# A change to a kernel

A Trainium2 kernel in Tile. Each change is traced through the code before it is run; then its result is given, and at the end why.

## The inputs

From the reference program:

~~~python
kernel_name = 'mk_seq_preln_d1_jaxref_r4_f49497'
_drawn_inputs = setup_inputs
def setup_inputs(seed: int=0):
    np.random.seed(seed)
    _w = jnp.asarray
    def _L0_attn_setup():
        import jax, jax.numpy as jnp
        import numpy as np
        D_MODEL = 512
        GN_EPS = 1e-05
        key = jax.random.key(seed)
        ks = jax.random.split(key, 6)
        B, T, D = (4, 512, D_MODEL)
        s = 1.0 / np.sqrt(D)
        return {'x': jax.random.normal(ks[0], (B, T, D), dtype=jnp.float32), 'Wr': jax.random.normal(ks[1], (D, D), dtype=jnp.float32) * s, 'Wk': jax.random.normal(ks[2], (D, D), dtype=jnp.float32) * s, 'Wv': jax.random.normal(ks[3], (D, D), dtype=jnp.float32) * s, 'Wo': jax.random.normal(ks[4], (D, D), dtype=jnp.float32) * s, 'decay': jnp.ones((D,), dtype=jnp.float32) * 0.99, 'gn_weight': jnp.ones((D,), dtype=jnp.float32), 'gn_bias': jnp.zeros((D,), dtype=jnp.float32)}
    _L0_attn_in = _L0_attn_setup()
    def _L0_ffn_setup():
        import jax, jax.numpy as jnp
        import numpy as np
        E = 64
        K = 4
        H = 512
        I = 384
        C = 64
        B, S = (1, 512)
        key = jax.random.key(seed)
        ks = jax.random.split(key, 8)
        sh = 1.0 / np.sqrt(H).astype(np.float32)
        si = 1.0 / np.sqrt(I).astype(np.float32)
        return {'x': jax.random.normal(ks[0], (B, S, H), jnp.float32), 'w_router': jax.random.normal(ks[1], (E, H), jnp.float32) * sh, 'w_gate': jax.random.normal(ks[2], (E, H, I), jnp.float32) * sh, 'w_up': jax.random.normal(ks[3], (E, H, I), jnp.float32) * sh, 'w_down': jax.random.normal(ks[4], (E, I, H), jnp.float32) * si, 'w_sh_gate': jax.random.normal(ks[5], (H, I), jnp.float32) * sh, 'w_sh_up': jax.random.normal(ks[6], (H, I), jnp.float32) * sh, 'w_sh_down': jax.random.normal(ks[7], (I, H), jnp.float32) * si}
    _L0_ffn_in = _L0_ffn_setup()
    _d = {'L0_attn_x': _L0_attn_in['x'], 'L0_attn_Wr': _L0_attn_in['Wr'], 'L0_attn_Wk': _L0_attn_in['Wk'], 'L0_attn_Wv': _L0_attn_in['Wv'], 'L0_attn_Wo': _L0_attn_in['Wo'], 'L0_attn_decay': _L0_attn_in['decay'], 'L0_attn_gn_weight': _L0_attn_in['gn_weight'], 'L0_attn_gn_bias': _L0_attn_in['gn_bias'], 'L0_ffn_w_router': _L0_ffn_in['w_router'], 'L0_ffn_w_gate': _L0_ffn_in['w_gate'], 'L0_ffn_w_up': _L0_ffn_in['w_up'], 'L0_ffn_w_down': _L0_ffn_in['w_down'], 'L0_ffn_w_sh_gate': _L0_ffn_in['w_sh_gate'], 'L0_ffn_w_sh_up': _L0_ffn_in['w_sh_up'], 'L0_ffn_w_sh_down': _L0_ffn_in['w_sh_down']}
    _x0 = _d['L0_attn_x']
    _d['L0_attn_x'] = jax.random.normal(jax.random.fold_in(jax.random.key(seed), 1), (2, 1024, 512), dtype=_x0.dtype)
    del _x0
    return _d
def setup_inputs(seed=0):
    import zlib
    import numpy as np
    out = dict(_drawn_inputs(seed))
    spreads = {'L0_attn_decay': (0.9900000095367432, 0.2),
     'L0_attn_gn_weight': (1.0, 0.2),
     'L0_attn_gn_bias': (0.0, 0.1)}
    factors = {}
    for name, (base, spread) in spreads.items():
        noise = np.random.default_rng([zlib.crc32(name.encode()), seed]).standard_normal(out[name].shape)
        drawn = base * np.exp(spread * noise) if base else spread * noise
        out[name] = jnp.asarray(drawn.astype(out[name].dtype))
    for name, factor in factors.items():
        out[name] = (out[name] * factor).astype(out[name].dtype)
    return out
~~~

## The kernel

This version passes the check below. Parts that the changes do not touch are left out, as marked.

~~~python
import math
from contextlib import ExitStack
import concourse.bass as bass
import concourse.tile as tile
from concourse import mybir
from concourse.masks import make_identity, make_upper_triangular
from concourse._compat import with_exitstack
F32 = mybir.dt.float32
F32R = mybir.dt.float32r
BF16 = mybir.dt.bfloat16
I32 = mybir.dt.int32
U32 = mybir.dt.uint32
AF = mybir.ActivationFunctionType
ALU = mybir.AluOpType
AX = mybir.AxisListType
PSUM = bass.MemoryType.PSUM
# ... lines 17 to 25 left out
P = 128
B, T = 2, 1024
N, D, E, I = B * T, 512, 64, 384
K = 4
C = 64
KC = D // P
IC = I // P
G = 512
NT = N // P
NG = N // G
TG = G // P
GB = T // G
TB = T // P
ND = NT // 2
NP = E // 2
SPARE = 2 * C
# ... lines 42 to 45 left out
EARLY = 13
# ... lines 47 to 54 left out
DUE_R0 = 120.0
DUE_R1, STEP_R1 = 300.0, 8.0
DUE_PAIR, STEP_PAIR = 122.0, 14.0
DUE_SHARED, STEP_SHARED = 320.0, 11.0
# ... lines 59 to 65 left out
        self.engine, self.cost, self.run, self.needs, self.take, self.give = engine, cost, run, needs, take, give
        self.after, self.due, self.dma, self.pace = after, due, dma, pace
# ... lines 68 to 83 left out
    def add(self, name, engine, cost, run, needs=(), after=(), take=None, give=(), due=math.inf, dma=0, pace=False):
# ... lines 85 to 87 left out
        give = give if isinstance(give, list) else [give] if give else []
        for key in give:
# ... lines 90 to 125 left out
        for key, pool in s.take.items():
# ... lines 127 to 131 left out
        for key in s.give:
# ... lines 133 to 196 left out
):
    nc = tc.nc
    PE, DVE, ACT, POOL, SP = "PE", "DVE", "ACT", "POOL", "SP"
    NB, NQ, NHOT, NAR = 12, 4, 2, 2
    plan = Plan(
# ... lines 202 to 229 left out
    const = ctx.enter_context(tc.tile_pool(name="const", bufs=1))
    dram = ctx.enter_context(tc.tile_pool(name="dram", bufs=1, space=DRAM))
    psum = ctx.enter_context(tc.tile_pool(name="psum", bufs=1, space=PSUM, reuse_waits="tile"))
    work = ctx.enter_context(tc.tile_pool(name="work", bufs=1, reuse_waits="tile"))
    late = tc.alloc_tile_pool(name="late", bufs=1, side="right", reuse_waits="tile")
    xn_d = dram.tile([SPARE + N, D], F32, name="xn_d")
    def mm_tile(key, name):
        return psum.tile([P, 512], F32, tag=plan.tag[key], name=name)
    def tr_tile(key, name):
        return psum.tile([P, 4, P], F32, tag=plan.tag[key], name=name)
    def b_tile(key, name, shape=(P, D), dtype=F32):
        return work.tile(list(shape), dtype, tag=plan.tag[key], name=name)
    table = psum.tile([P, 512], F32, name="table")
    ident = const.tile([P, P], F32, name="ident")
    make_identity(nc, ident)
# ... lines 245 to 248 left out
    zero = const.tile([P, 1], F32, name="zero")
    nc.vector.memset(zero, 0.0)
    before = const.tile([P, P], BF16, name="before")
    ones_bf = const.tile([P, P], BF16, name="ones_bf")
    iota_e = const.tile([P, E], F32, name="iota_e")
# ... lines 254 to 261 stand in the diff
    gw = const.tile([P, KC], F32, name="gw")
    gb = const.tile([P, KC], F32, name="gb")
    dd = const.tile([P, KC], F32, name="dd")
    xn2T = {}
    for g in range(GB):
        xn2T[g] = const.tile([P, KC, G], F32, name=f"xn2T_{g}")
    def mm3(ps, lh, ll, rh, rl, first, last):
        nc.tensor.matmul(ps, lh, rh, start=first, stop=False)
        nc.tensor.matmul(ps, lh, rl, start=False, stop=False)
        nc.tensor.matmul(ps, ll, rh, start=False, stop=last)
    def step(name, engine, cost, run, *needs, **kw):
        plan.add(name, engine, cost, run, needs, **kw)
    def in_parts(name, engine, cost, parts, run, *needs, part_needs=None, after=(), take=None, give=None, due=math.inf):
        names = [f"{name}/{n}" for n in range(parts - 1)] + [name]
        for n in range(parts):
            step(
                names[n], engine, cost / parts, lambda n=n: run(n), *needs, *(part_needs(n) if part_needs else ()),
                after=[names[n - 1]] if n else after, take={} if n else take, give=give if n == parts - 1 else None, due=due,
            )
    def in_turn(name, engine, runs, *needs, take=None, give=None, due=math.inf):
        names = [f"{name}/{n}" for n in range(len(runs) - 1)] + [name]
        for n, (cost, run) in enumerate(runs):
            step(
                names[n], engine, cost, run, *([names[n - 1]] if n else needs), take={} if n else take,
                give=give if n == len(runs) - 1 else None, due=due,
            )
    def rows_of(t):
        return slice(SPARE + t * P, SPARE + (t + 1) * P)
    xts = {}
    def load_x(t):
        xts[t] = b_tile(("x", t), f"x_{t}")
        nc.sync.dma_start(xts[t], x[t * P : (t + 1) * P, :])
    stages = {}
    def load_w(c, n):
        if n == 0:
            if c % 2 == 0:
                stages["w", c // 2] = late.tile([P, 2, 3, NW], F32, tag=plan.tag["W", c // 2], name=f"stage_w_{c}")
        nc.sync.dma_start(stages["w", c // 2][:, c % 2, n, :], w_kvr[c, :, n, :])
    def split_hi(c, n):
        if n == 0:
            w_hl[c] = work.tile([P, 2, 3, NW], F32R, tag=plan.tag["w", c], name=f"w_hl_{c}")
        src = stages["w", c // 2][:, c % 2, n, :]
        nc.scalar.copy(w_hl[c][:, 0, n, :], src)
    def split_lo(c, n):
        src = stages["w", c // 2][:, c % 2, n, :]
        nc.gpsimd.tensor_tensor(w_hl[c][:, 1, n, :], src, w_hl[c][:, 0, n, :].bitcast(F32), ALU.subtract)
# ... lines 308 to 312 left out
    for c in range(KC):
        for n in range(3):
# ... lines 315 to 318 left out
            step(
                f"hi.{c}.{n}", ACT, 0.52, lambda c=c, n=n: split_hi(c, n), f"w.{c}.{n}",
                after=[f"hi.{c}.{n - 1}"] if n else (), take={("w", c): f"w{c}"} if n == 0 else {},
            )
            step(f"lo.{c}.{n}", POOL, 1.225, lambda c=c, n=n: split_lo(c, n), f"hi.{c}.{n}", give=("W", c // 2))
# ... lines 324 to 331 left out
    def iotas():
        any_iota = dict(allow_small_or_imprecise_dtypes=True)
        consts["before_f"] = b_tile("before_f", "before_f", (P, P))
        make_upper_triangular(nc, consts["before_f"], val=1.0, diag=False)
        nc.gpsimd.iota(iota_e, [[1, E]], base=0, channel_multiplier=0, **any_iota)
        nc.gpsimd.iota(tok_1, [[P, NT]], base=1, channel_multiplier=1, **any_iota)
        nc.gpsimd.iota(to_spare, [[0, 1]], base=1 - SPARE, channel_multiplier=1, **any_iota)
        nc.gpsimd.iota(from_last[:, :E], [[-1, E]], base=E - 1, channel_multiplier=0, **any_iota)
        nc.gpsimd.iota(from_last[:, E:], [[0, 1]], base=E - 1, channel_multiplier=-1, **any_iota)
    def more_constants():
# ... lines 342 to 352 stand in the diff
    vec = nc.vector
    decays = [
        lambda: vec.tensor_scalar(z, dec, -1.0, 80.0, ALU.mult, ALU.min),
        lambda: vec.tensor_scalar(z, z, -80.0, None, ALU.max),
        lambda: vec.tensor_scalar(n_i, z, 1.0 / math.log(2.0), None, ALU.mult),
# ... lines 358 to 360 left out
        lambda: vec.tensor_scalar(pow2, n_f, 127.0, float(1 << 23), ALU.add, ALU.mult),
# ... lines 362 to 393 left out
        tr = trs[t] = tr_tile(("tr_a", t), "tr_a")
# ... lines 395 to 408 left out
    def add_norm(t):
# ... lines 410 to 423 left out
        step(
            f"nl.{t}", DVE, 0.6, lambda: norm_lo(t), f"nh.{t}", give=("tr_a", t),
            due=DUE_N1 + STEP_N1 * (t - TB) if t >= TB else math.inf,
# ... lines 427 to 500 left out
        of = f"{g}.{c}"
# ... lines 502 to 537 left out
        key = (group, b)
# ... lines 539 to 547 left out
    orders = [[(g, c) for g in range(GB) for c in range(KC)], STATES_1]
# ... lines 549 to 587 left out
        give=["Wo"] + [("gbc", c) for c in range(KC)],
# ... lines 589 to 603 left out
    def group_norm(b):
# ... lines 605 to 611 left out
        def mean():
            q["ps"] = tr_tile(("gn", b, 0), "ps_gn")[:, 0, 0:1]
# ... lines 614 to 619 left out
        def var():
            q["ps"] = tr_tile(("gn", b, 1), "ps_gn")[:, 0, 0:1]
# ... lines 622 to 628 left out
        def row():
            row = late.tile([P, D], F32, name=f"gn_row_{b}", tag="gn_row")
# ... lines 631 to 633 left out
        step(f"gm.{b}", PE, 0.1, mean, f"ga.{b}", "consts", take={("gn", b, 0): "tr"})
        in_turn(f"gd.{b}", DVE, deviation, f"gm.{b}", give=("gn", b, 0))
        step(f"gv.{b}", PE, 0.1, var, f"gd.{b}", take={("gn", b, 1): "tr"})
        step(f"ge.{b}", DVE, 0.07, plus_eps, f"gv.{b}", give=("gn", b, 1))
        step(f"gp.{b}", POOL, 0.46, power, f"ge.{b}")
        step(f"gs.{b}", DVE, 0.07, shift, f"gp.{b}")
        step(
            f"gr.{b}", DVE, 0.66, row, f"gs.{b}", "rbc", "rwc",
            *([f"row.{d}.{i}" for d in range(ND // 2) for i in range(2)] if b else []),
# ... lines 643 to 649 stand in the diff
    def out_load(d, i):
        t = 2 * d + i
        x2s[t] = b_tile(("x2", t), f"x2_{t}")
        nc.sync.dma_start(x2s[t], x[t * P : (t + 1) * P, :])
    def add_duo(d, due):
        ts = (2 * d, 2 * d + 1)
        b = d // (ND // B)
# ... lines 657 to 659 left out
        def sm(name, shape, dtype=F32):
            q[name] = small(plan.tag[SET], name, shape, dtype)
            return q[name]
        def o(i, c):
            cols = slice((n + i) * P, (n + i + 1) * P)
            if c == 0:
                q["po", i] = mm_tile(("po", d, i), "ps_o")
            mm3(
                q["po", i],
# ... lines 669 to 677 left out
        def add(i):
            if i == 0:
                sm("sum", [2])
            xt = x2s[ts[i]]
            nc.vector.scalar_tensor_tensor(
                xt, q["po", i], gn[b][0], xt, ALU.mult, ALU.add, accum_out=q["sum"][:, i : i + 1]
# ... lines 684 to 709 left out
            tr = q["tr", i] = tr_tile(("tr_b", ts[i]), "tr_b")
            for c in range(KC):
                nc.tensor.transpose(tr[:, c, :], q["xn", i][:, c * P : (c + 1) * P], ident)
        def turned(i):
            if d == ND // 2 and i == 0:
                both = work.tile([P, GB, KC, G], F32, tag=plan.tag["xn2T"], name="xn2T_late")
# ... lines 716 to 736 left out
        def top():
# ... lines 738 to 744 left out
            nc.vector.tensor_tensor(
                sm("s", [2, K]), top[:, :, :K], top[:, :, 0:1].to_broadcast([P, 2, K]), ALU.subtract
            )
            nc.vector.tensor_copy(sm("idx_f", [2, K]), idx[:, :, :K])
        def sigmoid():
            nc.scalar.activation(q["s"], q["s"], AF.Sigmoid)
        def hot():
            q["hot"] = const.tile([P, 2, K, E], BF16, tag=plan.tag["hot", d], name="hot")
            nc.vector.tensor_tensor(
                q["hot"].rearrange("p i k e -> p (i k) e"),
                (perm if b else iota_e).unsqueeze(1).to_broadcast([P, 2 * K, E]),
                q["idx_f"].rearrange("p i k -> p (i k)").unsqueeze(2).to_broadcast([P, 2 * K, E]),
                ALU.is_equal,
            )
        def mask():
            half = const.tile([P, 2, K // 2, E], BF16, tag="half", name="half")
            nc.vector.tensor_tensor(half, q["hot"][:, :, : K // 2], q["hot"][:, :, K // 2 :], ALU.add)
            nc.vector.tensor_tensor(sm("mask", [2, E], BF16), half[:, :, 0], half[:, :, 1], ALU.add)
        odds = [
            lambda: nc.vector.tensor_scalar(sm("w", [2, K]), q["s"], -1.0, 1.0, ALU.mult, ALU.add),
            lambda: nc.vector.reciprocal(q["w"], q["w"]),
            lambda: nc.vector.tensor_tensor(q["w"], q["s"], q["w"], ALU.mult),
            lambda: nc.vector.tensor_reduce(sm("tot", [2]), q["w"], AX.X, ALU.add),
            lambda: nc.vector.reciprocal(q["tot"], q["tot"]),
        ]
        def parts():
            w = q["w"]
            vals = sm("vals", [2, K, 2], F32R)
            nc.gpsimd.tensor_tensor(w, w, q["tot"].unsqueeze(2).to_broadcast([P, 2, K]), ALU.mult)
            nc.gpsimd.tensor_copy(vals[:, :, :, 0], w)
            nc.gpsimd.tensor_tensor(vals[:, :, :, 1], w, vals[:, :, :, 0].bitcast(F32), ALU.subtract)
        def before_it():
            pr = q["pr"] = tr_tile(("pr", d), "ps_rank").rearrange("p (i h) c -> p i (h c)", i=2)
            for i in range(2):
                terms = [(before, q["mask"][:, i, :])]
                if i == 1:
                    terms.append((ones_bf, q["mask"][:, 0, :]))
# ... lines 782 to 788 stand in the diff
            q["entry", i] = work.tile([P, K, 3, E], F32R, tag=plan.tag["entry", ts[i]], name="entry")
            nc.scalar.activation(
                q["entry", i][:, :, 0, :], q["hot"][:, i], AF.Copy, scale=tok_1[:, ts[i] : ts[i] + 1]
            )
        def entry_w(i):
            nc.gpsimd.tensor_tensor(
                q["entry", i][:, :, 1:, :],
                q["hot"][:, i].unsqueeze(2).to_broadcast([P, K, 2, E]),
                q["vals"][:, i].bitcast(F32).unsqueeze(3).to_broadcast([P, K, 2, E]),
                ALU.mult,
            )
        def count():
            runs[d] = const.tile([P, E], BF16, name=f"run_{d}")
            nc.gpsimd.tensor_tensor(runs[d], q["mask"][:, 0, :], q["mask"][:, 1, :], ALU.add)
            if d % (ND // B) > 0:
                nc.gpsimd.tensor_tensor(runs[d], runs[d], runs[d - 1], ALU.add)
        def places():
            q["places"] = b_tile(("places", d), "places", (P, 2, K, E))
            nc.vector.tensor_tensor(
# ... lines 808 to 836 stand in the diff
            t = ts[i]
            step(
                s_("ld", i), SP, 0.1, lambda i=i: out_load(d, i), "m2.%d.%d" % orders[b][LOAD_AT],
                take={("x2", t): "b:x2"}, dma=BLOCK,
            )
            in_parts(
                s_("o", i), PE, 2.56, KC, lambda c, i=i: o(i, c),
                part_needs=lambda c: [f"oh.{g}.{c}", f"ol.{g}.{c}", f"woh.{c}", f"wol.{c}"],
                take={("po", d, i): "mm:po"}, give=list(out_groups[g]),
            )
            step(s_("row", i), POOL, 1.225, lambda i=i: row(i), s_("ld", i), f"gr.{b}")
            step(
                s_("add", i), DVE, 0.67, lambda i=i: add(i), s_("row", i), s_("o", i), *([s_("add", 0)] if i else []),
                take={} if i else {SET: "q"}, give=("po", d, i),
# ... lines 851 to 859 left out
        first = s_("turned", 0)
        for i in range(2):
# ... lines 862 to 866 left out
            step(
                s_("turn", i), PE, 0.45, lambda i=i: turn(i), s_("norm", i), take={("tr_b", t): "tr"}, give=("xn", t)
            )
            late_first = b and d == ND // 2 and i == 0
            step(
                s_("turned", i), ACT, 0.48, lambda i=i: turned(i), s_("turn", i),
                *([f"turned.{ND // 2}.0"] if b and not late_first else []),
                take={"xn2T": "xn2T"} if late_first else {}, give=("tr_b", t),
            )
        step(s_("logits"), PE, 0.95, logits, s_("turned", 0), s_("turned", 1), "w_rt", take={("pe", d): "mm"})
        step(s_("lgc"), ACT, 0.27, logits_copy, s_("logits"), take={("lg", d): "b"}, give=("pe", d))
        step(s_("lgt"), PE, 0.25, logits_turn, s_("lgc"), "consts", take={("pl", d): "tr"}, give=("lg", d))
        step(s_("top"), DVE, 0.75, top, s_("lgt"), give=("pl", d))
        step(s_("sig"), ACT, 0.1, sigmoid, s_("top"))
        step(s_("hot"), DVE, 0.61, hot, s_("top"), *(["sort.result"] if b else []), take={("hot", d): "hot"})
# ... lines 882 to 884 left out
        prev = [f"count.{d - 1}"] if d % (ND // B) else []
        step(
            s_("prev"), PE, 0.2, before_it, s_("mask"), *prev, *(["sort.keys"] if b else []), take={("pr", d): "tr"}
        )
        if d % (ND // B) < ND // B - 1 or not b:
            step(s_("count"), POOL, 0.55, count, s_("mask"), *prev, due=due - 6)
        for i in range(2):
            step(s_("etok", i), ACT, 0.4, lambda i=i: entry_tok(i), s_("hot"), take={("entry", ts[i]): "entry"})
            step(s_("ew", i), POOL, 0.93, lambda i=i: entry_w(i), s_("parts"), s_("etok", i))
# ... lines 894 to 900 stand in the diff
                give=[("at_rank", d), ("entry", ts[i]), ("hot", d), SET], due=due,
            )
            before_these = [s_("place", i)]
    group_norm(0)
    for d in range(ND // 2):
        add_duo(d, DUE_R0 - 3.0 * (ND // 2 - 1 - d))
    order_i = const.tile([1, E], I32, name="order_i")
    order_1 = const.tile([1, 2 * FIRST], I32, name="order_1")
# ... lines 909 to 952 stand in the diff
                nc.vector.tensor_copy(order_i, tr[:1, 0, :E])
                nc.vector.tensor_copy(perm, tr[:, 0, :E])
                nc.vector.tensor_reduce(least[:, 0:1], tr[:1, 1, : 2 * EARLY], AX.X, ALU.min)
            else:
                nc.vector.tensor_copy(order_1, tr[:1, 0, : 2 * FIRST])
                nc.vector.tensor_scalar(
                    col[:, 3:4], col[:, 2:3], 2.0 * FIRST, -2.0 * T, ALU.min, ALU.mult
# ... lines 960 to 966 stand in the diff
        )
        step(
            f"{name}.keys", DVE, 0.7, keys, f"{name}.count",
            take={key["rows"]: "b", key["e"]: "b", **({} if lead else {"place_first": "b"})},
            give=[key["tr"], key["rows"]],
        )
        step(f"{name}.places", PE, 0.1, places, f"{name}.keys", take={key["tr2"]: "tr"}, give=[key["e"]] + ([] if lead else ["place_first"]))
        step(
            f"{name}.result", DVE, 0.3, result, f"{name}.places", take={} if lead else {"ahead": "b"}, give=key["tr2"], due=due
        )
# ... lines 977 to 1042 stand in the diff
        add_state(1, s, g, c, DUE_S1 + STEP_S1 * (s + 1))
# ... lines 1044 to 1050 stand in the diff
        flights.append(dma.ins)
        if len(flights) > IN_FLIGHT:
            tc.add_manual_dep(
                dma.ins,
                flights[-1 - IN_FLIGHT].name,
# ... lines 1056 to 1058 left out
    def load(j, n, h, key):
        src, ch = ((w_gate, KC), (w_up, KC), (w_down, IC))[n]
        if h == 0:
            pool = late if plan.tag[key] in ("OB", "OC") else work
            loaded[key] = pool.tile([P, 2, SHW], F32, tag=plan.tag[key], name=f"w{n}_{j}")
        e = nc.values_load(
# ... lines 1065 to 1068 left out
            skip_runtime_bounds_check_because="it is an expert's number",
        )
        paced(nc.sync.dma_start(loaded[key][:, h], src[bass.ds(e, 1)].rearrange("e (p c) i -> p (e c i)", c=ch)))
    def add_pair(j, slots, first_rows, due):
        q = {}
        of = f"{slots}.{j}"
        def key(k):
            return (k, of)
        def weights(n):
            return loaded["w", n, of].rearrange("p h (c i) -> p h c i", c=(KC, KC, IC)[n])
        rows = slice(0, SPARE + T) if first_rows else slice(0, SPARE + N)
        def gather():
            q["xg"] = b_tile(key("xg"), f"xg_{j}")
            nc.gpsimd.indirect_dma_start(
                out=q["xg"],
                out_offset=None,
                in_=xn_d[rows, :],
# ... lines 1086 to 1088 left out
            tr = q["tr"] = tr_tile(key("tr_x"), "tr_x")
            for c in range(KC):
                nc.tensor.transpose(tr[:, c, :], q["xg"][:, c:D:KC], ident)
        def turned():
            q["xgT"] = b_tile(key("xgT"), "xgT", (P, KC, P))
            nc.vector.tensor_copy(q["xgT"], q["tr"])
        def mm_in(k, c):
            if c == 0:
                q[k] = mm_tile(key(f"p{k}"), f"ps_{k}")
            w = weights(k)
            for h in range(2):
                half = slice(h * C, (h + 1) * C)
                nc.tensor.matmul(
                    q[k][half, :I], q["xgT"][:, c, half], w[:, h, c, :], start=(c == 0), stop=(c == KC - 1)
                )
        def sigmoid():
            q["hg"] = b_tile(key("hg"), "hg", (P, I))
# ... lines 1106 to 1108 left out
        def turn_h():
            tr = q["trh"] = tr_tile(key("tr_h"), "tr_h")
            for c in range(IC):
                nc.tensor.transpose(tr[:, c, :], q["hg"][:, c:I:IC], ident)
        def turned_h():
            q["hT"] = b_tile(key("hT"), "hT", (P, IC, P))
            nc.scalar.copy(q["hT"], q["trh"][:, :IC, :])
        def mm_out(c):
            if c == 0:
                q["py"] = mm_tile(key("py"), "ps_y")
            w = weights(2)
            for h in range(2):
                half = slice(h * C, (h + 1) * C)
                nc.tensor.matmul(
                    q["py"][half, :], q["hT"][:, c, half], w[:, h, c, :], start=(c == 0), stop=(c == IC - 1)
                )
        def weigh():
            q["y"] = b_tile(key("y"), "y")
            nc.scalar.activation(q["y"], q["py"], AF.Copy, scale=w_g[:, j : j + 1])
# ... lines 1128 to 1134 stand in the diff
            )
        loads = getattr(plan, "loads", [])
        plan.loads = loads
        for n in range(3):
            for h in range(2):
                w = ("w", n, of)
                step(
                    f"l{n}.{h}.{of}", SP, 0.85, lambda n=n, h=h: load(j, n, h, ("w", n, of)),
                    "first.result" if j < FIRST else "sort.result", after=loads[-1:],
                    take={} if h else {w: "ring"}, dma=4 * P * SHW, pace=True, due=due - DUE_LOADS[n],
                )
                loads.append(f"l{n}.{h}.{of}")
        step(f"ga.{of}", POOL, 1.04, gather, f"{slots}.2", take={key("xg"): "b:xg"}, dma=BLOCK)
        step(f"pt.{of}", PE, 0.45, turn, f"ga.{of}", take={key("tr_x"): "tr", key("xgT"): "b:xgT"}, give=key("xg"))
        step(f"px.{of}", DVE, 0.6, turned, f"pt.{of}", give=key("tr_x"))
        for k in range(2):
            in_parts(
                f"p{k}.{of}", PE, 2.7, KC, lambda c, k=k: mm_in(k, c), f"px.{of}", f"l{k}.0.{of}", f"l{k}.1.{of}",
                after=[f"p0.{of}"] if k else (), take={key(f"p{k}"): "mm"}, give=[("w", k, of), key("xgT")],
# ... lines 1154 to 1157 left out
                f"t{k}.{of}", DVE, 0.47, lambda k=k: times(k), f"p{k}.{of}", f"t0.{of}" if k else f"sg.{of}", give=key(f"p{k}")
            )
        step(f"th.{of}", PE, 0.32, turn_h, f"t1.{of}", take={key("tr_h"): "tr", key("hT"): "b:hT"}, give=key("hg"))
        step(f"hh.{of}", ACT, 0.38, turned_h, f"th.{of}", give=key("tr_h"))
        in_parts(
# ... lines 1163 to 1169 stand in the diff
                f"s{h}.{of}", POOL, 1.04, lambda h=h: scatter(h), f"py.{of}", *([f"s0.{of}"] if h else []),
                take={acc: "acc"}, give=[acc, key("y")], dma=BLOCK // 2, due=due + 5,
            )
    for j in range(NP):
        add_pair(j, "early" if j < EARLY else "late", j < EARLY, DUE_PAIR + STEP_PAIR * (j + 1))
    sh = {}
    def widen():
        late.release()
        sh["pool"] = tc.alloc_tile_pool(name="shared", bufs=1, side="right", reuse_waits="tile")
    def shared_load(n):
        src, ch = ((w_sh_gate, KC), (w_sh_up, KC), (w_sh_down, IC))[n]
        sh["st", n] = work.tile([P, SHW], F32, tag=plan.tag["wsh", n], name=f"stage_sh_{n}")
        nc.sync.dma_start(
            sh["st", n].rearrange("p (c i) -> p c i", c=ch), src.rearrange("(c p) i -> p c i", p=P)
        )
    def shared_hi(n):
        if n < 2:
            sh[n, 0] = sh["pool"].tile([P, SHW], F32R, name=f"wsh_h{n}")
            nc.scalar.copy(sh[n, 0], sh["st", n])
        else:
            for ic in range(IC):
                sh["down", ic] = b_tile(("down", ic), f"wsh_h{n}_{ic}", (P, D), F32R)
                nc.scalar.copy(sh["down", ic], sh["st", n][:, ic * D : (ic + 1) * D])
    def shared_lo(n):
# ... lines 1194 to 1196 left out
        else:
            for ic in range(IC):
                ds = slice(ic * D, (ic + 1) * D)
# ... lines 1200 to 1248 left out
            sh["po", g, i] = mm_tile(("pso", g, i), "ps_so")
# ... lines 1250 to 1265 left out
    UNITS = IC + TG
    for g in range(NG):
# ... lines 1268 to 1274 left out
        for ic in range(IC):
            due = DUE_SHARED + STEP_SHARED * (UNITS * g + ic + 1)
            for n in range(2):
                in_parts(
                    f"si.{g}.{ic}.{n}", PE, 2.56, KC, lambda c, g=g, ic=ic, n=n: shared_in(g, ic, n, c), f"shd.{n}",
                    part_needs=lambda c: [f"xl.{g}.{c}"], take={("psh", g, ic, n): "mm"}, give=("xh", g), due=due,
# ... lines 1281 to 1283 left out
            for n in range(2):
                step(
                    f"sm.{of}.{n}", DVE, 0.61, lambda g=g, ic=ic, n=n: shared_times(g, ic, n), f"si.{of}.{n}",
                    f"sm.{of}.0" if n else f"ss.{of}", give=("psh", g, ic, n),
                )
            step(
                f"sh.{of}", ACT, 0.52, lambda g=g, ic=ic: shared_h_hi(g, ic), f"sm.{of}.1",
                *([f"sh.{g}.0"] if ic else []), take={} if ic else {("shT", g): "sh_hT"},
            )
            step(f"sl.{of}", DVE, 0.6, lambda g=g, ic=ic: shared_h_lo(g, ic), f"sh.{of}", give=("sg", g, ic), due=due)
        for i in range(TG):
            due = DUE_SHARED + STEP_SHARED * (UNITS * g + IC + i + 1)
            of = f"{g}.{i}"
            in_parts(
                f"so.{of}", PE, 1.92, IC, lambda ic, g=g, i=i: shared_out(g, i, ic), "shd.2",
                part_needs=lambda ic: [f"sl.{g}.{ic}"],
                take={("pso", g, i): "mm"}, give=("shT", g), due=due,
            )
            step(f"sc.{of}", ACT, 0.48, lambda g=g, i=i: shared_copy(g, i), f"so.{of}", take={("ysh", g, i): "b:ysh"}, give=("pso", g, i))
            acc = ("acc", "sh", g, i)
            step(
                f"sy.{of}", POOL, 1.04, lambda g=g, i=i: shared_store(g, i), f"sc.{of}", take={acc: "acc"},
                give=[acc, ("ysh", g, i)], dma=BLOCK,
            )
    with tc.manual_schedule(engines=ENGINES):
# ... lines 1309 to 1326 stand in the diff
                w = pool.tile([P, 2, SHW], F32, tag=f"rest_{n}", name=f"rest_{n}")
                for h in range(2):
                    e = nc.values_load(
                        (order_1 if j < FIRST else order_i)[0:1, 2 * j + h : 2 * j + h + 1],
                        engines=[SP_ENGINE],
                        min_val=0,
                        max_val=E - 1,
                        skip_runtime_bounds_check_because="it is an expert's number",
                    )
                    nc.sync.dma_start(w[:, h], src[bass.ds(e, 1)].rearrange("e (p c) i -> p (e c i)", c=ch))
                ws.append(w.rearrange("p h (c i) -> p h c i", c=ch))
            xg = pool.tile([P, D], F32, tag="rest_x", name="rest_x")
            nc.gpsimd.indirect_dma_start(
                out=xg,
                out_offset=None,
                in_=xn_d[:, :],
                in_offset=bass.IndirectOffsetOnAxis(ap=rows_g[:, j : j + 1], axis=0),
            )
            tr = psum.tile([P, 4, P], F32, tag="tr0", name="rest_tr")
            for c in range(KC):
                nc.tensor.transpose(tr[:, c, :], xg[:, c:D:KC], ident)
            xT = pool.tile([P, KC, P], F32, tag="rest_xT", name="rest_xT")
            nc.vector.tensor_copy(xT, tr)
            ps = [psum.tile([P, 512], F32, tag=f"mm{k}", name=f"rest_p{k}") for k in range(3)]
            for k in range(2):
                for h in range(2):
                    half = slice(h * C, (h + 1) * C)
                    for c in range(KC):
                        nc.tensor.matmul(
                            ps[k][half, :I], xT[:, c, half], ws[k][:, h, c, :], start=(c == 0), stop=(c == KC - 1)
# ... lines 1357 to 1361 left out
            tr = psum.tile([P, 4, P], F32, tag="tr1", name="rest_trh")
            for c in range(IC):
                nc.tensor.transpose(tr[:, c, :], hg[:, c:I:IC], ident)
            hT = pool.tile([P, IC, P], F32, tag="rest_hT", name="rest_hT")
            nc.scalar.copy(hT, tr[:, :IC, :])
            for h in range(2):
                half = slice(h * C, (h + 1) * C)
                for c in range(IC):
                    nc.tensor.matmul(ps[2][half, :], hT[:, c, half], ws[2][:, h, c, :], start=(c == 0), stop=(c == IC - 1))
            y = pool.tile([P, D], F32, tag="rest_y", name="rest_y")
            nc.scalar.activation(y, ps[2], AF.Copy, scale=weight[:, j : j + 1])
# ... lines 1373 to 1379 stand in the diff
                )
    taken = nc.values_load(
        least[0:1, 0:1], min_val=0, max_val=T, skip_runtime_bounds_check_because="it is a count of tokens"
    )
    with tc.If(taken < FULL):
        with tc.tile_pool(name="rest", bufs=1) as pool:
            rest(pool)
def kernel(**inputs):
# ... lines 1388 to 1390 left out
    def get(name):
        return np.asarray(inputs[name])
    def by_partition(v):
        return v.reshape(-1, 128).T
    def by_chunk(w):
        return w.reshape(KC, P, KC, P).transpose(0, 3, 2, 1)
    x = get("L0_attn_x")
    arrays = {
        "x": x.reshape(-1, x.shape[-1]),
        "w_kvr": np.stack([by_chunk(get(f"L0_attn_W{n}")) for n in "kvr"], axis=2).reshape(KC, P, 3, KC * P),
        "woT": get("L0_attn_Wo").T,
        "decay": by_partition(get("L0_attn_decay")),
        "gn_w": by_partition(get("L0_attn_gn_weight")),
        "gn_b": by_partition(get("L0_attn_gn_bias")),
        "w_routerT": get("L0_ffn_w_router").T,
        "w_gate": get("L0_ffn_w_gate"),
        "w_up": get("L0_ffn_w_up"),
        "w_down": get("L0_ffn_w_down"),
        "w_sh_gate": get("L0_ffn_w_sh_gate"),
        "w_sh_up": get("L0_ffn_w_sh_up"),
        "w_sh_down": get("L0_ffn_w_sh_down"),
# ... lines 1412 to 1425 left out
~~~

## The check

Each version is built for the chip and then run in the instruction-level simulator with its race detector on. The run must end, and the outputs must be finite and agree with the reference within bounds. A version can fail by a data race, a semaphore race, a deadlock, NaN or inf, wrong values, a read of memory that it has not written, or a refusal by the build. The simulator fills memory that was never written with NaN and refuses most reads of bytes that still belong to an earlier tile. Tile gives a tile its slot at its first write; tiles of one tag take their slots in the order in which the code first writes them, while other ready work may be reordered; a deadlock over slots is found when the kernel is built. The race detector takes semaphore waits and drains, with what follows from them, as order. Queue order serves between TensorE's matmuls and transposes, except in the row-tile case below; on another engine it does not order a compute instruction's write after an earlier compute instruction's read, whatever the distance. It also counts as data races, when nothing orders them, two engines on one PSUM bank and 32-partition quadrant, reads included; two matmuls from different row tiles of one tiling mode into one bank and quadrant; and two Pool instructions in which different Q7 cores both read or both write the same 16 partitions, the cores being counted from each operand's start partition. A wait on an engine's compute instruction covers its earlier compute instructions. Most reads of SBUF or PSUM bytes last written under another tensor's name are refused, padding included.

## Change 1, to the kernel above

~~~diff
--- before.py
+++ after.py
@@ -254,8 +254,8 @@
     tok_1 = const.tile([P, NT], F32, name="tok_1")
     to_spare = const.tile([P, 1], F32, name="to_spare")
     from_last = const.tile([P, E + 1], F32, name="from_last")
-    halves = const.tile([C, 2, P], F32R, name="halves")
     ident2 = const.tile([P, E], F32, name="ident2")
+    ident2_r = const.tile([P, E], F32R, name="ident2_r")
     ones_r = const.tile([P, P], F32R, name="ones_r")
     w_rt = const.tile([P, KC, E], F32, name="w_rt")
     dec = const.tile([P, KC], F32, name="dec")
@@ -342,11 +342,8 @@
         nc.vector.tensor_copy(before, consts["before_f"])
         nc.vector.memset(ones_bf, 1.0)
         nc.vector.tensor_tensor(ident2, ident[:, :E], ident[:, E:], ALU.add)
-        for h in range(2):
-            for n in range(2):
-                nc.vector.tensor_scalar(
-                    halves[:, h, n * C : (n + 1) * C], ident[:C, :C], float(h == n), None, ALU.mult
-                )
+        nc.vector.tensor_copy(ident2_r, ident2)
+        nc.vector.tensor_scalar(from_last[E:, E:], from_last[E:, E:], float(E), None, ALU.add)
         nc.vector.tensor_scalar(ones_r, ident, 0.0, 1.0, ALU.mult, ALU.add)
     z, n_f, f = (const.tile([P, KC], F32, name=n) for n in ("z", "n_f", "f"))
     n_i, pow2 = (const.tile([P, KC], I32, name=n) for n in ("n_i", "pow2"))
@@ -643,7 +640,7 @@
         )
     runs, x2s = {}, {}
     perm = const.tile([P, E], F32, name="perm")
-    to_place = const.tile([E, E], F32R, name="to_place")
+    to_place = const.tile([P, E], F32R, name="to_place")
     counts = const.tile([E, P], F32R, name="counts")
     def small(q, name, shape, dtype=F32):
         return const.tile([P] + shape, dtype, tag=f"{name}.{q}", name=name)
@@ -782,7 +779,7 @@
                 if d % (ND // B) > 0:
                     terms.append((ones_bf, runs[d - 1]))
                 if b:
-                    terms.append((counts, to_place))
+                    terms.append((counts, to_place[:E]))
                 for m, (lhsT, rhs) in enumerate(terms):
                     nc.tensor.matmul(pr[:, i, :E], lhsT, rhs, start=(m == 0), stop=(m == len(terms) - 1))
         def entry_tok(i):
@@ -808,29 +805,28 @@
                 q["places"], q["hot"], q["pr"][:, :, :E].unsqueeze(2).to_broadcast([P, 2, K, E]), ALU.mult
             )
         def rank():
-            rank = sm("rank", [2 * K + 1])
-            nc.vector.memset(rank[:, 2 * K :], 0.0)
             nc.vector.tensor_reduce(
-                rank[:, : 2 * K], q["places"].rearrange("p i k e -> p (i k) e"), AX.X, ALU.add
+                sm("rank", [2 * K]), q["places"].rearrange("p i k e -> p (i k) e"), AX.X, ALU.add
             )
         def at_rank():
-            q["at_rank"] = work.tile([P, 2 * K + 1, C], F32R, tag=plan.tag["at_rank", d], name="at_rank")
+            q["at_rank"] = work.tile([P, 2 * K, C], F32R, tag=plan.tag["at_rank", d], name="at_rank")
             nc.vector.tensor_tensor(
                 q["at_rank"],
-                iota_e.unsqueeze(1).to_broadcast([P, 2 * K + 1, C]),
-                q["rank"].unsqueeze(2).to_broadcast([P, 2 * K + 1, C]),
+                iota_e.unsqueeze(1).to_broadcast([P, 2 * K, C]),
+                q["rank"].unsqueeze(2).to_broadcast([P, 2 * K, C]),
                 ALU.is_equal,
             )
         def place(i):
             for k in range(K):
                 m = i * K + k
-                nc.tensor.matmul(
-                    table[:, : 3 * E],
-                    q["at_rank"][:, m : m + 2, :].rearrange("p n c -> p (n c)"),
-                    q["entry", i][:, k].rearrange("p v e -> p (v e)"),
-                    start=(d % (ND // B) == 0 and m == 0),
-                    stop=(d % (ND // B) == ND // B - 1 and m == 2 * K - 1),
-                )
+                for n in range(2):
+                    nc.tensor.matmul(
+                        table[:, n * C : (n + 1) * C],
+                        q["entry", i][:, k, n : n + 2].rearrange("p v e -> p (v e)"),
+                        q["at_rank"][:, m, :],
+                        start=(d % (ND // B) == 0 and m == 0 and n == 0),
+                        stop=(d % (ND // B) == ND // B - 1 and m == 2 * K - 1 and n == 1),
+                    )
         def s_(name, i=None):
             return f"{name}.{d}" if i is None else f"{name}.{d}.{i}"
         for i in range(2):
@@ -894,7 +890,7 @@
         step(s_("places"), DVE, 0.61, places, s_("prev"), take={("places", d): "b"}, give=("pr", d))
         step(s_("rank"), DVE, 0.75, rank, s_("places"), give=("places", d))
         step(s_("atr"), DVE, 0.67, at_rank, s_("rank"), take={("at_rank", d): "ar"})
-        before_these = [f"place.{d - 1}.1"] if d % (ND // B) else ["early.0"] if b else []
+        before_these = [f"place.{d - 1}.1"] if d % (ND // B) else ["tab.0"] if b else []
         for i in range(2):
             step(
                 s_("place", i), PE, 0.43, lambda i=i: place(i), s_("atr"), s_("etok", i), s_("ew", i), *before_these,
@@ -909,44 +905,45 @@
     least = const.tile([1, 2], I32, name="least")
     tok_g = const.tile([P, NP], U32, name="tok_g")
     w_g = const.tile([P, NP], F32, name="w_g")
-    tok_s = const.tile([C, E], U32, name="tok_s")
-    first = const.tile([C, 3, E], F32R, name="first")
+    tok_s = const.tile([P, E], U32, name="tok_s")
+    tables = [const.tile([P, 2, 2, C], F32R, name=f"table_{b}") for b in range(B)]
     so = {}
     def add_sort(name, d, lead, due):
         so = sorts[name] = {}
         key = {k: (name, k) for k in ("tr", "tr2", "rows", "e")}
-        col = so["col"] = const.tile([E, 4], F32, name=f"key_{name}")
+        col = so["col"] = const.tile([P, 4], F32, name=f"key_{name}")
         def count():
             tr = so["tr"] = tr_tile(key["tr"], "ps_sort")
             nc.tensor.matmul(tr[:, 0, :E], ones_bf, runs[d], start=True, stop=not lead)
             if lead:
                 nc.tensor.matmul(tr[:, 0, :E], lead["ahead"], ident[:E, :E], start=False, stop=True)
-            nc.tensor.matmul(tr[:E, 1, :1], runs[d], ones_bf[:, :1], start=True, stop=True)
+            for h in range(2):
+                nc.tensor.matmul(tr[h * E : (h + 1) * E, 1, :1], runs[d], ones_bf[:, :1], start=True, stop=True)
         def keys():
             tr = so["tr"]
-            rows = b_tile(key["rows"], "keys", (E, 3, E))
+            rows = b_tile(key["rows"], "keys", (P, 2, E))
             if lead:
                 nc.vector.tensor_copy(counts, tr[:E, 1, :1].to_broadcast([E, P]))
-                nc.vector.tensor_tensor(col[:, 0:1], tr[:E, 1, :1], lead["col"][:, 3:4], ALU.add)
+                nc.vector.tensor_tensor(col[:, 0:1], tr[:, 1, :1], lead["col"][:, 3:4], ALU.add)
             else:
-                nc.vector.tensor_copy(col[:, 0:1], tr[:E, 1, :1])
-            nc.vector.tensor_scalar(col[:, 1:2], col[:, 0:1], float(E), from_last[:E, E:], ALU.mult, ALU.add)
+                nc.vector.tensor_copy(col[:, 0:1], tr[:, 1, :1])
+            nc.vector.tensor_scalar(col[:, 1:2], col[:, 0:1], float(E), from_last[:, E:], ALU.mult, ALU.add)
             nc.vector.scalar_tensor_tensor(
-                rows[:, 0, :], tr[:E, 0, :E], float(E), from_last[:E, :E], ALU.mult, ALU.add
+                rows[:, 0, :], tr[:, 0, :E], float(E), from_last[:, :E], ALU.mult, ALU.add
             )
             nc.vector.tensor_scalar(rows[:, 1, :], rows[:, 0, :], col[:, 1:2], None, ALU.is_gt)
             nc.vector.tensor_reduce(col[:, 2:3], rows[:, 1, :], AX.X, ALU.add)
-            place = so["place"] = to_place if lead else b_tile("place_first", "place_first", (E, E), F32R)
-            nc.vector.tensor_scalar(place, iota_e[:E, :], col[:, 2:3], None, ALU.is_equal)
+            place = so["place"] = to_place if lead else b_tile("place_first", "place_first", (P, E), F32R)
+            nc.vector.tensor_scalar(place, iota_e, col[:, 2:3], None, ALU.is_equal)
             so["e"] = b_tile(key["e"], "number", (E, P), F32R)
             nc.vector.tensor_scalar(
                 so["e"], from_last[:E, E:].to_broadcast([E, P]), -1.0, float(E - 1), ALU.mult, ALU.add
             )
         def places():
             tr = so["tr2"] = tr_tile(key["tr2"], "ps_sorted")
-            nc.tensor.matmul(tr[:, 0, :E], so["e"], so["place"], start=True, stop=True)
+            nc.tensor.matmul(tr[:, 0, :E], so["e"], so["place"][:E], start=True, stop=True)
             if lead:
-                nc.tensor.matmul(tr[:, 1, :E], counts, to_place, start=True, stop=True)
+                nc.tensor.matmul(tr[:, 1, :E], counts, to_place[:E], start=True, stop=True)
         def result():
             tr = so["tr2"]
             if lead:
@@ -960,7 +957,7 @@
                 )
                 nc.vector.tensor_scalar(col[:, 3:4], col[:, 3:4], 4.0 * FIRST * T, None, ALU.add)
                 so["ahead"] = b_tile("ahead", "ahead", (E, P))
-                nc.vector.tensor_copy(so["ahead"], col[:, 3:4].to_broadcast([E, P]))
+                nc.vector.tensor_copy(so["ahead"], col[:E, 3:4].to_broadcast([E, P]))
         needs = [f"{n}.result" for n in sorts if n != name]
         step(
             f"{name}.count", PE, 0.1, count, f"count.{d}", *needs, take={key["tr"]: "tr"}, give="ahead" if lead else None
@@ -977,66 +974,54 @@
     sorts = {}
     add_sort("first", SORT_AT, None, DUE_R0 - 8)
     add_sort("sort", ND // B - 1, sorts["first"], DUE_R0)
-    def table_out():
-        nc.scalar.copy(first.rearrange("p v e -> p (v e)"), table[:C, : 3 * E])
-    def table_turn():
-        tr = so["tr3"] = tr_tile("turn_t", "ps_turn_t")
-        for v in range(3):
-            nc.tensor.transpose(tr[:E, v, :C], first[:, v, :].bitcast(F32), ident[:C, :C])
-    def table_turned():
-        so["turned"] = work.tile([E, 4, C], F32R, tag=plan.tag["turned_t"], name="turned_t")
-        nc.vector.tensor_copy(so["turned"][:, :3, :], so["tr3"][:E, :3, :C])
-        nc.vector.tensor_copy(so["turned"][:, 3, :], so["tr3"][:E, 2, :C])
-    def table_places():
-        for v in range(3):
-            nc.tensor.matmul(
-                table[:, v * E : (v + 1) * E],
-                so["turned"][:, v : v + 2, :].rearrange("p n c -> p (n c)"),
-                to_place,
-                start=(v == 0),
-                stop=(v == 2),
-            )
-    step("tab_c", ACT, 0.22, table_out, f"place.{ND // B - 1}.1")
-    step("tab_t", PE, 0.25, table_turn, "tab_c", take={"turn_t": "tr"})
-    step("tab_u", DVE, 0.3, table_turned, "tab_t", take={"turned_t": "ar"}, give="turn_t")
-    step("tab0", PE, 0.25, table_places, "tab_u", "sort.keys", give="turned_t")
-    def slots_of_pairs(lo, hi, ent, pt):
-        lo2, hi2 = lo - lo % 2, hi + hi % 2
-        pt = pt[:, : 3 * (hi2 - lo2)].rearrange("p (v j) -> p v j", v=3)
+    def table_out(b):
+        src = table[:, : 2 * C].rearrange("p (n c) -> p n c", n=2).unsqueeze(2).to_broadcast([P, 2, 2, C])
+        nc.scalar.copy(tables[b], src)
+    def what_is_in(b):
+        return [
+            (tables[b][rows, n].rearrange("p d c -> p (d c)"), rows)
+            for n, rows in ((0, slice(0, E)), (1, slice(0, E)), (1, slice(E, 2 * E)))
+        ]
+    def slots_of(lo, hi, terms, pt):
+        n = 2 * (hi - lo)
+        for m, (b, to) in enumerate(terms):
+            for v, (lhsT, rows) in enumerate(what_is_in(b)):
+                nc.tensor.matmul(
+                    pt[:, v * n : (v + 1) * n],
+                    lhsT,
+                    to[rows, 2 * lo : 2 * hi],
+                    start=(m == 0 and v == 0),
+                    stop=(m == len(terms) - 1 and v == 2),
+                )
+        return pt[:, : 3 * n].rearrange("p (v n) -> p v n", v=3)
+    def slots_rows(pt, free, rows_s, rows_g):
+        nc.vector.tensor_scalar(free, pt[:, 0, :], 0.0, to_spare, ALU.is_equal, ALU.mult)
+        nc.vector.scalar_tensor_tensor(rows_s, pt[:, 0, :], SPARE - 1.0, free, ALU.add, ALU.add)
         for h in range(2):
-            nc.tensor.matmul(pt, halves[:, h, :], ent[:, :, 2 * lo2 + h : 2 * hi2 : 2], start=(h == 0), stop=(h == 1))
-        return pt[:, :, lo - lo2 : hi - lo2]
-    def slots_rows(pt, tok, free, rows_g, rows_s, weight):
-        m = weight.shape[1]
-        free_g, free_s = free[:, :m], free[:C, NP : NP + 2 * m]
-        nc.vector.tensor_scalar(free_g, pt[:, 0, :], 0.0, to_spare, ALU.is_equal, ALU.mult)
-        nc.vector.scalar_tensor_tensor(rows_g, pt[:, 0, :], SPARE - 1.0, free_g, ALU.add, ALU.add)
-        nc.vector.tensor_scalar(free_s, tok, 0.0, to_spare[:C], ALU.is_equal, ALU.mult)
-        nc.vector.scalar_tensor_tensor(rows_s, tok, SPARE - 1.0, free_s, ALU.add, ALU.add)
-        nc.vector.tensor_copy(weight, pt[:, 1, :])
-        nc.vector.tensor_tensor(weight, pt[:, 2, :], weight, ALU.add)
-    def add_slots(lo, hi, name, need, ent, due, plus=None):
+            half = slice(h * C, (h + 1) * C)
+            nc.vector.tensor_copy(rows_g[half, :], rows_s[half, h::2])
+    def slots_weights(pt, weight):
+        for h in range(2):
+            half = slice(h * C, (h + 1) * C)
+            nc.vector.tensor_copy(weight[half, :], pt[half, 1, h::2])
+        for h in range(2):
+            half = slice(h * C, (h + 1) * C)
+            nc.vector.tensor_tensor(weight[half, :], pt[half, 2, h::2], weight[half, :], ALU.add)
+    def add_slots(lo, hi, name, terms, due, *needs):
+        js, es = slice(lo, hi), slice(2 * lo, 2 * hi)
         sl = {}
-        def get():
-            flat = ent.rearrange("p v e -> p (v e)")
-            if plus is None:
-                nc.vector.tensor_copy(flat, table[:C, : 3 * E])
-            else:
-                nc.vector.tensor_tensor(
-                    flat, table[:C, : 3 * E], plus.rearrange("p v e -> p (v e)").bitcast(F32), ALU.add
-                )
         def both():
-            sl["pt"] = slots_of_pairs(lo, hi, ent, mm_tile((name, "pt"), "ps_slots"))
+            sl["pt"] = slots_of(lo, hi, terms, mm_tile((name, "pt"), "ps_slots"))
         def rows():
-            free = b_tile((name, "free"), "free", (P, NP + E))
-            js, es = slice(lo, hi), slice(2 * lo, 2 * hi)
-            slots_rows(sl["pt"], ent[:, 0, es].bitcast(F32), free, tok_g[:, js], tok_s[:, es], w_g[:, js])
-        step(f"{name}.0", DVE, 0.25, get, need)
-        step(f"{name}.1", PE, 0.15, both, f"{name}.0", take={(name, "pt"): "mm"})
-        step(
-            f"{name}.2", DVE, 0.5, rows, f"{name}.1", take={(name, "free"): "b"}, give=[(name, "pt"), (name, "free")], due=due
-        )
-    add_slots(0, EARLY, "early", "tab0", first, DUE_R0 + 2)
+            free = b_tile((name, "free"), "free", (P, 2 * (hi - lo)))
+            slots_rows(sl["pt"], free, tok_s[:, es], tok_g[:, js])
+        def weights():
+            slots_weights(sl["pt"], w_g[:, js])
+        step(f"{name}.1", PE, 0.1 * len(terms), both, *needs, take={(name, "pt"): "mm"})
+        step(f"{name}.2", DVE, 0.4, rows, f"{name}.1", take={(name, "free"): "b"}, give=(name, "free"), due=due)
+        step(f"{name}.3", DVE, 0.3, weights, f"{name}.2", give=(name, "pt"), due=due + 1)
+    step("tab.0", ACT, 0.35, lambda: table_out(0), f"place.{ND // B - 1}.1")
+    add_slots(0, EARLY, "early", [(0, to_place)], DUE_R0 + 2, "tab.0", "sort.keys")
     for t in range(TB, NT):
         add_norm(t)
     for s, (g, c) in enumerate(orders[1]):
@@ -1044,7 +1029,8 @@
     group_norm(1)
     for d in range(ND // 2, ND):
         add_duo(d, DUE_R1 - STEP_R1 * (ND - 1 - d))
-    add_slots(EARLY, NP, "late", f"place.{ND - 1}.1", first, DUE_R1 + 2, first)
+    step("tab.1", ACT, 0.35, lambda: table_out(1), f"place.{ND - 1}.1")
+    add_slots(EARLY, NP, "late", [(0, to_place), (1, ident2_r)], DUE_R1 + 2, "tab.1")
     loaded = {}
     flights = []
     def paced(dma):
@@ -1128,7 +1114,7 @@
         def scatter(h):
             nc.gpsimd.indirect_dma_start(
                 out=out[rows, :],
-                out_offset=bass.IndirectOffsetOnAxis(ap=tok_s[:, 2 * j + h : 2 * j + h + 1], axis=0),
+                out_offset=bass.IndirectOffsetOnAxis(ap=tok_s[:C, 2 * j + h : 2 * j + h + 1], axis=0),
                 in_=q["y"][h * C : (h + 1) * C, :],
                 in_offset=None,
                 compute_op=ALU.add,
@@ -1163,7 +1149,7 @@
             f"po.{of}", PE, 2.7, IC, mm_out, f"hh.{of}", f"l2.0.{of}", f"l2.1.{of}", take={key("py"): "mm"},
             give=[("w", 2, of), key("hT")], due=due,
         )
-        step(f"py.{of}", ACT, 0.58, weigh, f"po.{of}", take={key("y"): "b:y"}, give=key("py"))
+        step(f"py.{of}", ACT, 0.58, weigh, f"po.{of}", f"{slots}.3", take={key("y"): "b:y"}, give=key("py"))
         for h in range(2):
             acc = ("acc", of, h)
             step(
@@ -1309,18 +1295,13 @@
         plan.run()
     sh["pool"].release()
     def rest(pool):
-        ent = pool.tile([C, 3, 2 * EARLY + 2], F32R, name="rest_slots")
-        is_2nd = pool.tile([C, 2 * EARLY + 2], F32, name="is_2nd")
-        free = pool.tile([P, NP + E], F32, name="rest_free")
+        free = pool.tile([P, 2 * EARLY], F32, name="rest_free")
         rows_g = pool.tile([P, EARLY], U32, name="rest_g")
-        rows_s = pool.tile([C, 2 * EARLY], U32, name="rest_s")
+        rows_s = pool.tile([P, 2 * EARLY], U32, name="rest_s")
         weight = pool.tile([P, EARLY], F32, name="rest_w")
-        all_slots = first[:, :, : 2 * EARLY + 2].bitcast(F32)
-        nc.vector.tensor_scalar(is_2nd, all_slots[:, 0, :], T + 0.5, None, ALU.is_gt)
-        for v in range(3):
-            nc.vector.tensor_tensor(ent[:, v, :], all_slots[:, v, :], is_2nd, ALU.mult)
-        pt = slots_of_pairs(0, EARLY, ent, psum.tile([P, 512], F32, tag="mm0", name="rest_pt"))
-        slots_rows(pt, ent[:, 0, : 2 * EARLY].bitcast(F32), free, rows_g, rows_s, weight)
+        pt = slots_of(0, EARLY, [(1, ident2_r)], psum.tile([P, 512], F32, tag="mm0", name="rest_pt"))
+        slots_rows(pt, free, rows_s, rows_g)
+        slots_weights(pt, weight)
         for j in range(EARLY):
             ws = []
             for n, (src, ch) in enumerate(((w_gate, KC), (w_up, KC), (w_down, IC))):
@@ -1373,7 +1354,7 @@
             for h in range(2):
                 nc.gpsimd.indirect_dma_start(
                     out=out[:, :],
-                    out_offset=bass.IndirectOffsetOnAxis(ap=rows_s[:, 2 * j + h : 2 * j + h + 1], axis=0),
+                    out_offset=bass.IndirectOffsetOnAxis(ap=rows_s[:C, 2 * j + h : 2 * j + h + 1], axis=0),
                     in_=y[h * C : (h + 1) * C, :],
                     in_offset=None,
                     compute_op=ALU.add,
~~~

### Trace

**1. The hunks, in order.**
- Constants: `halves` goes; `ident2_r` [128, 64] F32R is new.
- `more_constants`: fills `ident2_r`; adds 64 to `from_last[E:, E:]`.
- `to_place` grows to [128, 64]; old readers take `[:E]`.
- `rank`, `at_rank`: 9 columns become 8.
- `place`: operands swap; two matmuls per k into `table[:, 0:64]` and `[:, 64:128]`.
- Batch 1's first `place` needs `tab.0` instead of `early.0`.
- `tok_s` becomes [128, 64]; `first` becomes two `tables` [128, 2, 2, 64] F32R.
- Sort: `col`, `rows`, `place` use 128 partitions; the count matmul runs per half.
- `table_out`, `slots_of`, `slots_rows`, `slots_weights` replace the transpose path; steps `tab.0`, `tab.1`, `.3` are new.
- Scatters read `[:C]`; `py` needs `{slots}.3`; `rest` uses `tables[1]`.

**2. `from_last`.** The iota gives column 64 the value 63 − p. Adding 64 on partitions 64..127 gives 127 − p: 63 at p = 64, 0 at p = 127. Both halves hold 63 − (p mod 64). Is the add ordered before `keys`? `more_constants` already reads `before_f` from `iotas`, and the chain from routing to `keys` needs `consts` at `lgt`; the step that names `consts` is left out.

**3. Sort on 128 partitions.** For h = 0, 1 the matmul `runs[d]`ᵀ·`ones_bf[:, :1]` writes counts to partitions 0..63 and 64..127, column 128. All operands start at partition 0, so these differ only in column tile. A `start` clears bits only, and the group in `tr[:, 0, :E]` is already complete, so its data survives. `tr[:, 0, :E]` had M = 128 before. In `keys` every operand starts at partition 0. `col[:, 3:4]` is written on all 128 partitions by `result` before `lead["col"]` is read. `to_place[p, j]` = 1 where j is the place of expert p mod 64.

**4. `place`.** `entry[:, k, n:n+2]` is [128 tokens, 128]; `at_rank[:, m, :]` is [128, 64].
- n = 0: partitions 0..63 get token numbers, 64..127 high weights, columns 0..63.
- n = 1: partitions 0..63 high weights, 64..127 low weights, columns 64..127.

Does one `start` serve two column ranges? At d = 0, m = 0, n = 0 the start clears the bank's bits on four quadrants; n = 1 finds clear bits and overwrites; m = 1..7 and d = 1..3 add. The Trainium skill, "PSUM — Partial Sum Buffer", gives this as a working idiom for disjoint columns. At d = 4 the start repeats, and both ranges overwrite batch 0's data. Ranks of 64 and above match no `iota_e` column and drop.

**5. Readers of `table`.** `tab.0` (ACT) needs `place.3.1`; `place.4.0` needs `tab.0`; `tab.1` needs `place.7.1`. No DVE read of `table` remains. The copy reads 128 written columns through a step-0 dim and writes all 256 elements of `tables[b]` as F32R, as the removed `table_out` wrote `first`.

**6. Values in `slots_of`.** `tables[b][rows, n]` flattens to [64, 128], slots twice. Output: `pt[(d c), j]` = Σₑ table[e, c]·to[e, j].
- Early: n = 26, columns 0..25, 26..51, 52..77; rhs columns 0..25.
- Late: n = 38, columns 0..37, 38..75, 76..113; rhs columns 26..63.

v = 0 gives tokens, v = 1 high weights, v = 2 low weights. In late, m = 0 overwrites after one start and m = 1 adds. Batch 1's table is indexed by place through `perm`, so the identity fits; its ranks begin after `counts`, so slots are disjoint. `ident2_r[64:128]` is the identity, from `ident[:, E:]`. The arithmetic holds.

**7. Row tiles in `slots_of`.** Do all these matmuls use one row tile?
- v = 0 and v = 1: `rows = slice(0, E)`, so `lhsT` and `to[rows, …]` start at partition 0, K = 64.
- v = 2: `rows = slice(E, 2 * E)`, both operands start at partition 64, K = 64.

The Trainium skill, "TensorE: Matmul & The Clock Gate", states that the row of the tile position comes from where the operands start in SBUF. So v = 1 runs in row tile 0 and v = 2 in row tile 64, both 64 × 128, one tiling mode. Both write `pt`, from `mm_tile((name, "pt"), "ps_slots")`: [128, 512] fp32, one 2 KiB bank, all four quadrants.

What orders v = 2 after v = 1? They are consecutive TensorE instructions in the loop, with no wait or drain printed. They write disjoint columns (26..51 and 52..77), and `tables[0]` was completed by one ACT instruction that v = 0 already waits on, so no other engine's work falls between them. The Trainium skill, "PSUM — Partial Sum Buffer", states that different row tiles may not access one bank at once, that software must synchronise them, and that such writes raise the collision error. Under Tile two TensorE instructions get queue order only, and the check's rule denies queue order across row tiles. The removed code had K = 64 operands only at partition 0 (`halves`, `ent`, `turned`, `to_place`). This is a data race at `early.1`, on any schedule. `late.1` repeats it three times: (m0 v1, m0 v2), (m0 v2, m1 v0), (m1 v1, m1 v2); `rest` repeats it once.

**8. Rows and weights.** `free` = `to_spare` where the token is 0, so `rows_s` = 127 + (p − 127) = p for an empty slot and token + 127 otherwise. `rows_g[half]` takes column 2j + h: for h = 1, partitions 64..127 hold slots of expert 2j + 1, with spare rows 64..127. Scatter indices `[:C]` give spare rows 0..63, unique within one DMA, and `s1` follows `s0`. Row numbers stay below 2²⁴, exact through fp32. Input and output of each copy start on the same partition. Each weight op has one PSUM input.

**9. Steps and waits.** `.2` and `.3` both read `pt` on DVE; `pt` is given at `.3`, and `py` needs `.3` before reading `w_g`. `ga` needs `.2`, which writes `tok_g` and `tok_s`. `late.1` lists only `tab.1`, which follows `place.4.0` and so `tab.0` and `sort.keys`. No cycle appears.

**10. Build.** `tables` add 2 KiB per partition; `halves` (1 KiB) and `first` (768 B) go; `ident2_r` adds 256 B. The total cannot be formed from the printed lines. F32R matmuls have M = 128 and N = 64, 26, 38, all even. The half-height count matmuls are bf16. No printed operand breaks an engine rule.

**11. Forecast.** Values and memory coverage close in steps 2 to 6, 8 and 9. The fault in step 7 is certain whenever `early.1` runs: `(1, slice(E, 2 * E))` puts a matmul from row tile 64 into the bank that row tile 0 has just written, unordered. The run should stop there with a data race.

Verdict before the run: it fails with a data race (chance of passing: 24 in 100).

### Result

The version failed with a data race.

~~~text
PsumBankConflict: PSUM bank conflict (core 0): PE WRITE(ps_slots_1628) and the earlier PE WRITE(ps_slots_1628) both use PSUM bank 5, partitions 0-31, and nothing orders them: the earlier instruction is PE instruction #699 and engine PE is only synchronized with PE instructions through #694. PSUM collision: two Tensor Engine matmuls from different row tiles (stationary operands at SBUF partitions 0 and 64, tiling mode 64x128) write the same PSUM bank quadrant (partitions 0-127 and 0-127) without ordering. The PE array runs different row tiles of one tiling mode concurrently; on trn2 this is NRT error 1004 (PSUM_COLLISION) at 4 or more fp32 columns per matmul and silently wrong sums at 1-2 columns.
Prior Instruction I-1630 :  PE Matmult out=[dt.float32@ps_slots_1628_set+26:[[512, 128], [1, 26]]] in=[dt.float32r@to_place_114_set:[[64, 64], [1, 26]], dt.float32r@table_0_122_set+128:[[256, 64], [1, 128]]] start_tensor_calc=False stop_tensor_calc=False tile_size=(64, 128) tile_position=(0, 0) 
Current Instruction I-1631 :  PE Matmult out=[dt.float32@ps_slots_1628_set+52:[[512, 128], [1, 26]]] in=[dt.float32r@to_place_114_set+4096:[[64, 64], [1, 26]], dt.float32r@table_0_122_set+16512:[[256, 64], [1, 128]]] start_tensor_calc=False stop_tensor_calc=True tile_size=(64, 128) tile_position=(64, 0)  update:S[PE_49]+=6
~~~

## Trying a fix

Step 7 found it: I-1630 is v = 1 (+26, position (0, 0)), I-1631 is v = 2 (+52, position (64, 0)), both in `ps_slots_1628`. One K = 128 matmul over both weight halves removes row tile 64 from `early.1`, `late.1` and `rest`, needing no second bank.

~~~diff
--- before.py
+++ after.py
@@ -981,5 +981,5 @@
         return [
             (tables[b][rows, n].rearrange("p d c -> p (d c)"), rows)
-            for n, rows in ((0, slice(0, E)), (1, slice(0, E)), (1, slice(E, 2 * E)))
+            for n, rows in ((0, slice(0, E)), (1, slice(0, 2 * E)))
         ]
     def slots_of(lo, hi, terms, pt):
@@ -992,7 +992,7 @@
                     to[rows, 2 * lo : 2 * hi],
                     start=(m == 0 and v == 0),
-                    stop=(m == len(terms) - 1 and v == 2),
+                    stop=(m == len(terms) - 1 and v == 1),
                 )
-        return pt[:, : 3 * n].rearrange("p (v n) -> p v n", v=3)
+        return pt[:, : 2 * n].rearrange("p (v n) -> p v n", v=2)
     def slots_rows(pt, free, rows_s, rows_g):
         nc.vector.tensor_scalar(free, pt[:, 0, :], 0.0, to_spare, ALU.is_equal, ALU.mult)
@@ -1005,7 +1005,4 @@
             half = slice(h * C, (h + 1) * C)
             nc.vector.tensor_copy(weight[half, :], pt[half, 1, h::2])
-        for h in range(2):
-            half = slice(h * C, (h + 1) * C)
-            nc.vector.tensor_tensor(weight[half, :], pt[half, 2, h::2], weight[half, :], ALU.add)
     def add_slots(lo, hi, name, terms, due, *needs):
         js, es = slice(lo, hi), slice(2 * lo, 2 * hi)
~~~

`to_place` and `ident2_r` repeat their 64 rows on partitions 64..127, so the K = 128 product is high plus low weight, added in fp32. Token matmuls stay at K = 64, position 0. Mixing K = 64 and K = 128 in one bank has precedent in `before_it`. No space is added. The remaining risk is a second fault in `late`, the scatters or `rest`, which the stopped run never reached. Chance of passing: 85 in 100.

The patched version passed the check.

In the patched lines every operand in `slots_of` starts at partition 0, so row tile 64 is gone from it. The run passed in the simulator with the late slots and the scatters; it does not show whether `taken < FULL` let `rest` run, and the patched version was not run on a chip. The patch cures the fault. It gives up the separate low-weight columns and the vector add in `slots_weights`. A second `mm_tile` for v = 2 would be another place to mend.

## Why change 1 failed

The deciding rule is the one that step 7 cites: different row tiles of one tiling mode may not write one PSUM bank and quadrant at once. Disjoint columns do not help. Before the change, operands with K = 64 started only at partition 0, so one row tile wrote the slots. A chip would show the fault too: message and skill page both give error 1004 at 4 or more fp32 columns, and these write 26 (not run on a chip).

The trace in hindsight. Step 7 decided it, and it holds. The failing run settles step 10's open doubt: the build accepted the space and operands. That run stopped at `early.1`, so the three repeats in `late.1` and the one in `rest` were not reached; the patched version removes them through the same `slots_of`. Step 2 rested on the left-out `consts` step, and step 10 could not form the space total. The patched version leaves `place`, `table_out` and `slots_rows` as they are, so its pass supports steps 4 and 5 and the row numbers of step 8 in the simulator. It has no third column range and no second weight op, so those parts of steps 6 and 8 were not run to the end.

To carry over. When a change slices matmul operands to fewer than 128 partitions, list each matmul's operand start partition and output bank; different row tiles of one tiling mode, such as starts 0 and 64, into one bank and quadrant need a wait or an explicit drain between them, even with disjoint columns; separate PSUM tiles or, where the products are to be summed, one contraction over all the partitions avoid the pair.
